# A change to a kernel

A Trainium2 kernel in raw Bass. Each change is traced through the code before it is run; then its result is given, and at the end why.

## The inputs

The reference program's inputs, by name, type and shape:

~~~text
L0_attn_a_inputs_q: float32 [8, 512, 256]
L0_attn_a_Wq: float32 [256, 256]
L0_attn_a_bq: float32 [256]
L0_attn_a_Wk: float32 [256, 256]
L0_attn_a_bk: float32 [256]
L0_attn_a_Wv: float32 [256, 256]
L0_attn_a_bv: float32 [256]
L0_attn_a_Wo: float32 [256, 256]
L0_attn_a_bo: float32 [256]
L0_attn_b_in_proj_w: float32 [1024, 256]
L0_attn_b_conv_w: float32 [512, 512, 4]
L0_attn_b_conv_b: float32 [512]
L0_attn_b_dt_w: float32 [512, 512]
L0_attn_b_dt_b: float32 [512]
L0_attn_b_A_log: float32 [512, 16]
L0_attn_b_D: float32 [512]
L0_attn_b_B_w: float32 [16, 512]
L0_attn_b_C_w: float32 [16, 512]
L0_attn_b_out_w: float32 [256, 512]
L0_ffn_Wr: float32 [256, 8]
L0_ffn_br: float32 [8]
L0_ffn_W1: float32 [8, 256, 512]
L0_ffn_b1: float32 [8, 512]
L0_ffn_W2: float32 [8, 512, 256]
L0_ffn_b2: float32 [8, 256]
~~~

## The kernel

This version passes the check below. Parts that the changes do not touch are left out, as marked.

~~~python
from contextlib import ExitStack
import concourse.bass as bass
from concourse import mybir
P = 128
BATCH, SEQ, D = 8, 512, 256
TOK = BATCH * SEQ
NCH = TOK // P
CPB = SEQ // P
KD = D // P
HEAD = 16
HPT = P // HEAD
E, HID = 8, 512
KH = HID // P
# ... lines 14 to 19 stand in the diff
F32R = mybir.dt.float32r
I32 = mybir.dt.int32
U32 = mybir.dt.uint32
ALU = mybir.AluOpType
ACT = mybir.ActivationFunctionType
AX = mybir.AxisListType
ds = bass.DynSlice
# ... lines 27 to 44 left out
AT_BANKS = ((6, 0, 3), (7, 3, 3), (1, 6, 2))
C_ID, C_TRI, C_ONE, C_BLK = 0, P, 2 * P, 3 * P
C_RST = 4 * P
C_THR = C_RST + E * NCH
# ... lines 49 to 55 stand in the diff
        def S(name):
            if name not in sems:
                sems[name] = ctx.enter_context(nc.semaphore(name))
# ... lines 59 to 68 stand in the diff
        blk = cst[:, C_BLK:C_BLK + P]
        heads = cst[:, C_BLK:C_BLK + P].rearrange("p (h m) -> p h m", h=HPT)[:, :, 0]
        tapw = sb("tapw", [P, TAPS, KD, DI])
        zw = sb("zw", [P, KD, DI])
        dtw = sb("dtw", [P, KI, DI])
        bcw = sb("bcw", [P, KI, 2 * NS])
        outw = sb("outw", [P, KI, D])
        a_neg = sb("a_neg", [P, KI, NS])
        mvec = sb("mvec", [P, 3, KI])
        far = sb("far", [P, KI * NS])
        far_sum = sb("far_sum", [P, 1])
        far_flag = sb("far_flag", [P, 1], I32)
        stack = sb("stack", [2 * 2 * NS, 2 * NS], F32R)
# ... lines 82 to 91 stand in the diff
                self.at = at
            def take(self, n):
                v = arena[:, self.at:self.at + n]
                self.at += n
                assert self.at <= AR, self.at
                return v
        fs = Space(0)
        w1 = fs.take(E * KD * HID).rearrange("p (e k h) -> p e k h", e=E, k=KD)
        w2 = fs.take(E * KH * D).rearrange("p (e k d) -> p e k d", e=E, k=KH)
        b2 = fs.take(E * D).rearrange("p (e d) -> p e d", e=E)
        FEED = fs.at
        s = Space(FEED)
        wqkv = s.take(KD * 3 * D).rearrange("p (k n) -> p k n", k=KD)
        wo = s.take(KD * D).rearrange("p (k n) -> p k n", k=KD)
        bkv = s.take(2 * D)
        bo = s.take(D)
        bq = s.take(KD)
        a_xn = s.take(CPB * D).rearrange("p (c d) -> p c d", c=CPB)
        a_xt = s.take(KD * SEQ).rearrange("p (k t) -> p k t", k=KD)
        a_eq = s.take(KD * SEQ).rearrange("p (k t) -> p k t", k=KD)
        a_rq = s.take(KD * SEQ).rearrange("p (k t) -> p k t", k=KD)
        a_qf = s.take(KD * SEQ).rearrange("p (k t) -> p k t", k=KD)
        a_k = s.take(CPB * D).rearrange("p (c d) -> p c d", c=CPB)
        a_ek = s.take(CPB * D).rearrange("p (c d) -> p c d", c=CPB)
        a_v = s.take(CPB * KD * (P + 1)).rearrange("p (c k n) -> p c k n", c=CPB, k=KD)
        a_kv = s.take(KD * (P + HPT)).rearrange("p (k n) -> p k n", k=KD)
# ... lines 118 to 127 stand in the diff
        r_mx, r_se, r_m2, r_pf = [s.take(NCH) for _ in range(4)]
        r_tl, r_te, r_ba = [s.take(E) for _ in range(3)]
        assert s.at <= AR - KI * (DI + D)
# ... lines 131 to 137 stand in the diff
        t_y = [s.take(D) for _ in range(2)]
        s = Space(AR - KI * (DI + D))
        cw = s.take(KI * DI).rearrange("p (k n) -> p k n", k=KI)
        ipw = s.take(KI * D).rearrange("p (k n) -> p k n", k=KI)
        s = Space(0)
        m_u, m_dt, m_sz = [[s.take(KI * SEQ).rearrange("p (k t) -> p k t", k=KI) for _ in range(2)]
                           for _ in range(3)]
        m_w = s.take(KI * SEQ).rearrange("p (k t) -> p k t", k=KI)
        m_xn = s.take(CPB * D).rearrange("p (c d) -> p c d", c=CPB)
        m_xt = s.take(KD * (SEQ + PAD)).rearrange("p (k t) -> p k t", k=KD)
        m_a = [s.take(KI * SEQ).rearrange("p (k t) -> p k t", k=KI) for _ in range(2)]
        m_b = [s.take(KI * SEQ).rearrange("p (k t) -> p k t", k=KI) for _ in range(4)]
        m_q = s.take(KI * SEQ).rearrange("p (k t) -> p k t", k=KI)
        m_y = s.take(KI * SEQ).rearrange("p (k t) -> p k t", k=KI)
# ... lines 152 to 159 stand in the diff
        def load_ffn(eng, r):
            for e in range(E):
                eng.dma_start(w1[:, e], T["W1"][e].rearrange("(k p) h -> p k h", p=P)).then_inc(S(f"ld_ffn{r}"), 16)
                eng.dma_start(w2[:, e], T["W2"][e].rearrange("(k p) d -> p k d", p=P)).then_inc(S(f"ld_ffn{r}"), 16)
            eng.dma_start(b2, T["b2"].partition_broadcast(P)).then_inc(S(f"ld_ffn{r}"), 16)
        LD_FFN = 16 * (2 * E + 1)
        @block.sync
        def _(sp):
            xin = T["x"].rearrange("b (c p) d -> p b c d", p=P)
            for b in range(BATCH):
                if b == 1:
                    sp.dma_start(cst[:, :], T["cst"]).then_inc(S("ld_cst"), 16)
                sp.dma_start(x[:, b * CPB:(b + 1) * CPB, :], xin[:, b]).then_inc(S(f"ld_x{min(b, 1)}"), 16)
            sp.wait_ge(S("ld_x1"), 16 * (BATCH - 1))
            load_ffn(sp, 0)
            sp.wait_ge(S("a_xupd"), BATCH)
            sp.wait_ge(S("xs_zeroed"), 16)
            sp.dma_start(ipw, T["ip_x"].rearrange("(k p) d -> p k d", p=P)).then_inc(S("ld_ipw"), 16)
            for k in range(TAPS):
                if k:
                    sp.wait_ge(S("tap_mm"), KD * k)
                sp.dma_start(cw, T["conv"][k].rearrange("(k p) d -> p k d", p=P)).then_inc(S(f"ld_cw{k}"), 16)
# ... lines 182 to 219 stand in the diff
                xv = x[:, ds(CPB * b, CPB) if not isinstance(b, int) else slice(CPB * b, CPB * b + CPB), :]
                g.tensor_tensor(xv, xv, bo.unsqueeze(1).to_broadcast([P, CPB, D]), ALU.add).then_inc(S("a_bias"), 1)
            g.wait_ge(S("ld_a"), 16 * 7)
            a_bias(0)
            with g.Fori(1, BATCH) as b:
                a_bias(b)
            def scatter(r):
                g.wait_ge(S(f"f{r}_pos"), 1)
                if r == 0:
# ... lines 229 to 258 stand in the diff
            def pairs(b):
                for p in range(NS // 2):
                    n = 2 * p
                    for st in (n, n + 1):
                        if st in POOL_C:
                            g.wait_ge(S("m_scan"), NS * b + st + 1)
                            g.wait_ge(S("m_cs"), NPC * b + pool_c(st) + 1)
                            g.tensor_tensor(m_b[st % 4], m_b[st % 4], m_c[pool_c(st) % 2].unsqueeze(1).to_broadcast([P, KI, SEQ]),
                                            ALU.mult).then_inc(S("m_cp"), 1)
                    g.wait_ge(S("m_c"), NVC * b + n + 2 - pool_c(n + 2))
                    g.wait_ge(S("m_cp"), NPC * b + pool_c(n + 2))
                    g.wait_ge(S("m_nsum"), (NS // 2) * b + p)
                    g.tensor_tensor(m_q, m_b[n % 4], m_b[(n + 1) % 4], ALU.add).then_inc(S("m_q"), 1)
            pairs(0)
# ... lines 273 to 280 stand in the diff
            a.dma_start(wqkv[:, :, D:2 * D], T["Wk"].rearrange("(k p) n -> p k n", p=P)).then_inc(S("ld_a"), 16)
            a.dma_start(wqkv[:, :, 2 * D:3 * D], T["Wv"].rearrange("(k p) n -> p k n", p=P)).then_inc(S("ld_a"), 16)
            a.dma_start(wo, T["Wo"].rearrange("(k p) n -> p k n", p=P)).then_inc(S("ld_a"), 16)
            a.dma_start(bkv, T["bkv"].partition_broadcast(P)).then_inc(S("ld_a"), 16)
            a.dma_start(bo, T["bo"].partition_broadcast(P)).then_inc(S("ld_a"), 16)
            a.dma_start(bq, T["bq"]).then_inc(S("ld_a"), 16)
            a.dma_start(wr[:, :, :], T["Wr"].rearrange("(k p) e -> p k e", p=P)).then_inc(S("ld_r"), 16)
            a.dma_start(br[:, :], T["br"].partition_broadcast(P)).then_inc(S("ld_r"), 16)
            a.dma_start(b1t[:, :, :], T["b1"]).then_inc(S("ld_r"), 16)
            a.wait_ge(S("ld_x1"), 16 * (BATCH - 1))
            for dst, name in ((zw, "zw"), (dtw, "dtw"), (bcw, "bcw"), (outw, "outw")):
                a.dma_start(dst[:, :, :], T[name].rearrange("(k p) n -> p k n", p=P)).then_inc(S("ld_m"), 16)
            a.dma_start(a_neg[:, :, :], T["A_log"]).then_inc(S("ld_m"), 16)
            a.dma_start(mvec[:, :, :], T["mvec"]).then_inc(S("ld_m"), 16)
            def xt_copy(b):
                a.wait_ge(S("a_tr"), b + 1)
                if not (isinstance(b, int) and b == 0):
# ... lines 298 to 301 left out
            def attention(b, before, more):
                a.wait_ge(S("a_q"), b + 1)
                if not (isinstance(b, int) and b == 0):
                    a.wait_ge(S("a_qf"), b)
                for k in range(KD):
                    a.activation(a_eq[:, k, :], ps[2 + k][:, :], ACT.Exp, bias=bq[:, k:k + 1])
                    last = a.activation(a_rq[:, k, :], ps[2 + k][:, :], ACT.Relu, bias=bq[:, k:k + 1])
# ... lines 309 to 312 left out
                if not (isinstance(b, int) and b == 0):
                    a.wait_ge(S("a_kf"), b)
                a.activation(a_ek, a_k, ACT.Exp).then_inc(S("a_ek"), 1)
                if more:
# ... lines 317 to 331 left out
            def feed(r):
                for b in range(BATCH):
                    a.wait_ge(S(f"f{r}_tr"), b + 1)
# ... lines 335 to 338 left out
                    last.then_inc(S(f"f{r}_xt"), 1)
# ... lines 340 to 352 left out
                def xt(par, n):
                    a.wait_ge(S(f"f{r}_tr{par}"), n + 1)
                    a.wait_ge(S(f"f{r}_h{par}"), n)
                    a.activation(t_xt[par], ps[par][:, 0:KD * P].rearrange("p (k t) -> p k t", k=KD), ACT.Copy)\
                        .then_inc(S(f"f{r}_xt{par}"), 1)
                def relu(e, par, n):
                    a.wait_ge(S(f"f{r}_ht{par}"), n + 1)
                    a.wait_ge(S(f"f{r}_ymm{par}"), n)
                    for k in range(KH):
                        last = a.activation(t_ht[par][:, k, :], ps[4 + par][:, k * P:(k + 1) * P], ACT.Relu,
                                            bias=b1t[:, row(e), k:k + 1].rearrange("p a b -> p (a b)"))
# ... lines 364 to 367 left out
                H = TILES // 2
# ... lines 369 to 371 left out
                def turn(i, more):
                    relu(expert(2 * i), 0, i)
                    xt(0, i + 1)
                    relu(expert(2 * i + 1), 1, i)
                    if more:
                        xt(1, i + 1)
# ... lines 378 to 383 left out
            def m_xtcopy(n):
                a.wait_ge(S("m_tr"), n + 1)
# ... lines 386 to 405 left out
            def m_sigmoid(n, par):
                a.wait_ge(S("m_th"), KI * n + KI)
                a.activation(m_dt[par], m_dt[par], ACT.Copy, bias=0.5, scale=0.5).then_inc(S("m_dt0"), 1)
# ... lines 409 to 421 left out
            def m_scan(b, par, more):
                def decays(st):
                    n = NS * b + st
                    if not (isinstance(b, int) and n < 2):
# ... lines 426 to 431 left out
                for st in range(NS):
# ... lines 433 to 437 left out
                    a.activation(m_b[st % 4], m_b[st % 4], ACT.Copy, bias=1e-6).then_inc(S("m_eps"), 1)
                    if st in POOL_C:
                        a.wait_ge(S("m_cb"), n + 1)
                        i = pool_c(st)
                        if not (isinstance(b, int) and NPC * b + i < 2):
                            a.wait_ge(S("m_cp"), NPC * b + i - 1)
                        a.activation(m_c[i % 2], ps[3][:, :], ACT.Copy).then_inc(S("m_cs"), 1)
                    if st == 0:
                        m_zevac(b, par, KI - 1)
# ... lines 447 to 453 stand in the diff
            m_scan(0, 0, True)
            with a.Fori(0, (BATCH - 2) // 2) as i:
                m_scan(2 * i + 1, 1, True)
                m_scan(2 * i + 2, 0, True)
# ... lines 458 to 460 left out
        def _(v):
            chain = S("v_chain")
            count = [0]
            def link(ins):
                count[0] += 1
                ins.then_inc(chain, 1)
                v.wait_ge(chain, count[0])
            def row_stats(c):
                return v.bn_stats(out=stats[:, row(c), :].rearrange("p a s -> p (a s)"),
                                  in_=x[:, row(c), :].rearrange("p a d -> p (a d)"))
            def layer_norm_scales(lo=0, hi=NCH):
                me, m2e, mo, m2o = [stats[:, lo:hi, i] for i in (1, 2, 4, 5)]
                d, q, var, t = [w[:, lo:hi] for w in nw]
                v.tensor_tensor(d, me, mo, ALU.subtract)
                v.tensor_tensor(q, me, mo, ALU.add)
                link(v.tensor_tensor(t, m2e, m2o, ALU.add))
                v.tensor_scalar(mean[:, lo:hi], q, 0.5, None, ALU.mult)
                link(v.tensor_scalar(var, t, 1.0 / D, LN_EPS, ALU.mult, ALU.add))
                link(v.tensor_tensor(q, d, d, ALU.mult))
                link(v.scalar_tensor_tensor(out=d, in0=q, scalar=0.25, in1=var, op0=ALU.mult, op1=ALU.add))
                y = rstd[:, lo:hi]
                link(v.tensor_scalar(y.bitcast(I32), d.bitcast(I32), -0.5, 1597463007.0, ALU.mult, ALU.add))
                for _ in range(4):
                    link(v.tensor_tensor(q, y, y, ALU.mult))
                    link(v.scalar_tensor_tensor(out=t, in0=q, scalar=-0.5, in1=d, op0=ALU.mult, op1=ALU.mult))
                    link(v.scalar_tensor_tensor(out=y, in0=t, scalar=1.5, in1=y, op0=ALU.add, op1=ALU.mult))
            def ln_apply(out, c):
                return v.tensor_scalar(out, x[:, row(c), :].rearrange("p a d -> p (a d)"), mean[:, row(c)],
                                       rstd[:, row(c)], ALU.subtract, ALU.mult)
            def first_stats(lo, hi):
                for c in range(lo, hi):
                    last = row_stats(c)
                link(last)
                layer_norm_scales(lo, hi)
# ... lines 495 to 500 left out
            def a_kvbias(b):
                if not (isinstance(b, int) and b == 0):
                    v.wait_ge(S("a_kvmm"), b)
                for c in range(CPB):
# ... lines 505 to 507 left out
                    v.tensor_tensor(a_k[:, c, :], ps[4 + c % 2][:, 0:D], bkv[:, 0:D], ALU.add).then_inc(S("a_kb"), 1)
# ... lines 509 to 514 left out
            def a_normalise(b):
# ... lines 516 to 524 left out
                v.reciprocal(a_nr, a_nr).then_inc(S("a_nrec"), 1)
# ... lines 526 to 539 left out
            def a_mask(b):
                v.wait_ge(S("a_kvmm"), b + 1)
                for k in range(KD):
                    g = ps[4][:, k * (P + 1):(k + 1) * (P + 1)]
                    v.tensor_tensor(a_kv[:, k, 0:P], g[:, 0:P], blk, ALU.mult)
                    last = v.tensor_scalar(a_kv[:, k, P:P + HPT], heads, g[:, P:P + 1], None, ALU.mult)
                last.then_inc(S("a_mask"), 1)
            def a_update(b):
                v.wait_ge(S("a_ymm"), b + 1)
                v.wait_ge(S("a_bias"), b + 1)
                for h in range(2):
                    c = CPB * b + 2 * h
                    xv = x[:, ds(c, 2) if not isinstance(b, int) else slice(c, c + 2), :]
                    last = v.tensor_tensor(xv, ps[6 + h][:, :].rearrange("p (c d) -> p c d", c=2), xv, ALU.add)
                last.then_inc(S("a_xadd"), 1)
                v.wait_ge(S("a_xadd"), b + 1)
                for c in range(CPB):
                    last = row_stats(CPB * b + c)
                last.then_inc(S("a_xupd"), 1)
            def attention(b, before, more):
                if more:
# ... lines 561 to 570 left out
            first_stats(0, CPB)
            a_norm(0)
            v.wait_ge(S("ld_x1"), 16 * (BATCH - 1))
            first_stats(CPB, NCH)
            v.wait_ge(S("ld_a"), 16 * 7)
            v.wait_ge(S("ld_cst"), 16)
            v.wait_ge(S("a_vone"), 1)
            attention(0, False, True)
            with v.Fori(1, BATCH - 1) as b:
                attention(b, True, True)
            attention(BATCH - 1, True, False)
            a_normalise(BATCH - 1)
            a_update(BATCH - 1)
            v.wait_ge(S("xs_zeroed"), 16)
# ... lines 585 to 594 stand in the diff
                tot, cum = r_tot.rearrange(ec, e=E), r_cum.rearrange(ec, e=E)
                v.wait_ge(S("ld_r"), 16 * 3)
                v.wait_ge(S(f"f{r}_lgmm"), BATCH)
                v_log = ps[7][:, 0:NCH * E].rearrange(ce, e=E)
                link(v.tensor_tensor(lg, v_log, br[:, :].unsqueeze(1).to_broadcast([P, NCH, E]), ALU.add))
                link(v.tensor_reduce(r_mx, lg, AX.X, ALU.max))
                top = r_mx.unsqueeze(2).to_broadcast([P, NCH, E])
                link(v.tensor_tensor(eq, lg, top, ALU.is_equal))
                v.tensor_tensor(lg, lg, top, ALU.subtract).then_inc(S(f"f{r}_lg"), 1)
                link(v.tensor_tensor(eq, eq, cst[:, C_DESC:C_DESC + E].unsqueeze(1).to_broadcast([P, NCH, E]), ALU.mult))
                link(v.tensor_reduce(r_m2, eq, AX.X, ALU.max))
                v.tensor_tensor(oh, eq, r_m2.unsqueeze(2).to_broadcast([P, NCH, E]), ALU.is_equal)\
# ... lines 607 to 613 stand in the diff
                                          op0=ALU.mult, op1=ALU.add))
                link(v.tensor_tensor(r_cmp.rearrange(ec, e=E), cum[:, :, NCH - 1:NCH].to_broadcast([P, E, NCH]),
                                     cst[:, C_THR:C_THR + NCH].unsqueeze(1).to_broadcast([P, E, NCH]), ALU.is_gt))
                link(v.tensor_reduce(r_tl, r_cmp.rearrange(ec, e=E), AX.X, ALU.add))
                link(v.tensor_tensor_scan(out=r_te, data0=ones[:, 0:E], data1=r_tl, initial=0.0,
                                          op0=ALU.mult, op1=ALU.add))
                v.tensor_tensor(r_ba, r_te, r_tl, ALU.subtract)
                link(v.tensor_tensor(cum, cum, tot, ALU.subtract))
                link(v.tensor_scalar(r_ba, r_ba, float(P), -1.0, ALU.mult, ALU.add))
                link(v.tensor_tensor(cum, cum, r_ba.unsqueeze(2).to_broadcast([P, E, NCH]), ALU.add))
                link(v.tensor_tensor(pm, ps[5][:, 0:NCH * E].rearrange(ce, e=E), r_cum.rearrange("p (e c) -> p c e", e=E),
                                     ALU.add))
                link(v.tensor_tensor(pm, pm, oh, ALU.mult))
                link(v.tensor_reduce(r_pf, pm, AX.X, ALU.add))
                v.tensor_copy(pos[:, :], r_pf)
                c2 = r_cmp2.rearrange("p (j e) -> p j e", e=E)
                link(v.tensor_tensor(c2, cst[:, C_IOTA:C_IOTA + 40].unsqueeze(2).to_broadcast([P, 40, E]),
                                     r_te.unsqueeze(1).to_broadcast([P, 40, E]), ALU.is_ge))
                link(v.tensor_reduce(r_te40, c2, AX.X, ALU.add))
                v.tensor_scalar(tile_e[:, :], r_te40, float(E - 1), None, ALU.min).then_inc(S(f"f{r}_pos"), 1)
                def hid(par, n):
# ... lines 635 to 685 stand in the diff
                v.wait_ge(S("m_dt1"), n + 1)
                v.tensor_tensor(m_w, m_dt[par], m_u[par], ALU.mult).then_inc(S("m_w"), 1)
            def m_bclo(n, par):
                v.wait_ge(S("m_bchi"), n + 1)
                v.tensor_tensor(m_bc[par][2 * NS:4 * NS, :], ps[0][0:2 * NS, :], m_bc[par][0:2 * NS, :].bitcast(F32),
                                ALU.subtract).then_inc(S("m_bclo"), 1)
            def m_gate(n, par, o):
                v.wait_ge(S("m_zth"), KI * n + o + 1)
                v.scalar_tensor_tensor(out=m_sz[par][:, o, :], in0=m_sz[par][:, o, :], scalar=1.0,
                                       in1=ps[Z_BANK[o]][:, :], op0=ALU.add, op1=ALU.mult).then_inc(S("m_sz"), 1)
            def m_final(b, par):
                v.wait_ge(S("m_nsum"), (NS // 2) * (b + 1))
                v.wait_ge(S("m_sz"), KI * (b + 1))
                for k in range(KI):
                    last = v.scalar_tensor_tensor(out=m_y[:, k, :], in0=m_u[par][:, k, :], scalar=mvec[:, 2, k:k + 1],
                                                  in1=ps[4 + k][:, :], op0=ALU.mult, op1=ALU.add)
                last.then_inc(S("m_y0"), 1)
                v.wait_ge(S("m_y0"), b + 1)
                v.scalar_tensor_tensor(out=m_y, in0=m_y, scalar=0.5, in1=m_sz[par], op0=ALU.mult, op1=ALU.mult)\
                    .then_inc(S("m_y"), 1)
            def m_update(b, h):
                v.wait_ge(S("m_omm"), 2 * b + h + 1)
                c = CPB * b + 2 * h
                xv = x[:, ds(c, 2) if not isinstance(c, int) else slice(c, c + 2), :]
                v.tensor_tensor(xv, ps[h][:, :].rearrange("p (c d) -> p c d", c=2), xv, ALU.add)\
# ... lines 711 to 714 left out
                for c in range(CPB):
                    last = row_stats(CPB * b + c)
                last.then_inc(S("m_stat"), 1)
            def m_db(b, par, st):
# ... lines 719 to 722 left out
                elif not (isinstance(b, int) and b == 0):
# ... lines 724 to 726 left out
            def m_scan(b, par, before, more, clip):
                def scan(st):
# ... lines 729 to 734 left out
                    v.tensor_tensor_scan(out=bt, data0=m_a[st % 2].rearrange("p k t -> p (k t)"), data1=bt,
                                         initial=0.0, op0=ALU.mult, op1=ALU.add).then_inc(S("m_scan"), 1)
# ... lines 737 to 740 left out
                def c_product(st):
# ... lines 742 to 744 left out
                    v.tensor_tensor(m_b[st % 4], m_b[st % 4], ps[3][:, :].unsqueeze(1).to_broadcast([P, KI, SEQ]),
                                    ALU.mult).then_inc(S("m_c"), 1)
                def others(st):
                    if st == 0:
                        if more:
                            m_norm(b + 1)
# ... lines 751 to 755 left out
                    if more and st == NS - 2:
                        m_dtw(b + 1, 1 - par)
                        m_bclo(b + 1, 1 - par)
                    if more and st in GATE_AT:
                        m_gate(b + 1, 1 - par, GATE_AT.index(st))
                for st in range(0, NS, 2):
# ... lines 762 to 771 left out
                    elif more:
# ... lines 773 to 776 left out
            def m_all(clip):
                m_scan(0, 0, False, True, clip)
                with v.Fori(0, (BATCH - 2) // 2) as i:
# ... lines 780 to 786 stand in the diff
            m_bclo(0, 0)
            m_gate(0, 0, 2)
            v.wait_ge(S("m_w"), 1)
# ... lines 790 to 800 left out
        def _(t):
            def turned(bank, src, k, n):
                return t.transpose(bank, src[:, k * P:(k + 1) * P], ident)
            def a_turn(b):
                t.wait_ge(S("a_xn"), b + 1)
                if not (isinstance(b, int) and b == 0):
                    t.wait_ge(S("a_xt"), b)
                for k in range(KD):
                    for c in range(CPB):
                        last = turned(ps[k][:, c * P:(c + 1) * P], a_xn[:, c, :], k, c)
# ... lines 811 to 818 left out
            def a_keyvalue(b):
                for c in range(CPB):
                    if c >= 2:
                        t.wait_ge(S("a_kb"), CPB * b + c - 1)
                    for k in range(KD):
                        last = t.matmul(ps[4 + c % 2][:, :], a_xt[:, k, c * P:(c + 1) * P], wqkv[:, k, D:3 * D],
                                        start=(k == 0), stop=(k == KD - 1))
                    last.then_inc(S("a_kvp"), 1)
            def a_attend(b):
# ... lines 828 to 831 left out
                for bank, u0, n in AT_BANKS:
                    for u in range(u0, u0 + n):
                        c, k = u // KD, u % KD
                        at = (u - u0) * (P + HPT)
# ... lines 836 to 852 left out
            def a_out(b):
                t.wait_ge(S("a_ot"), b + 1)
                for c in range(CPB):
                    for k in range(KD):
                        last = t.matmul(ps[6 + c // 2][:, (c % 2) * D:(c % 2) * D + D], a_ot[:, k, c * P:(c + 1) * P],
                                        wo[:, k, :], start=(k == 0), stop=(k == KD - 1))
                last.then_inc(S("a_ymm"), 1)
            def attention(b, before, more):
# ... lines 861 to 867 left out
                if more:
                    a_turn(b + 1)
                a_kvmm(b)
            t.wait_ge(S("ld_cst"), 16)
# ... lines 872 to 875 left out
            with t.Fori(1, BATCH - 1) as b:
# ... lines 877 to 881 left out
            def feed(r):
# ... lines 883 to 887 left out
                for b in range(BATCH):
                    t.wait_ge(S(f"f{r}_xn"), b + 1)
                    if b >= 2:
# ... lines 891 to 897 stand in the diff
                logits(r, BATCH - 1)
                t.wait_ge(S(f"f{r}_oh"), 1)
                t.matmul(ps[5][:, 0:NCH * E], tri, r_oh, start=True, stop=True)
                t.matmul(ps[6][:, 0:NCH * E], ones, r_oh, start=True, stop=True).then_inc(S(f"f{r}_rank"), 1)
                if r == 0:
                    t.wait_ge(S("ld_ipw"), 16)
                    for k in range(TAPS):
                        t.wait_ge(S(f"ld_cw{k}"), 16)
                        for d in range(KD):
# ... lines 907 to 909 left out
                            for c in range(KI):
                                last = t.matmul(ps[n % 2][:, :], ipw[:, c, d * P:(d + 1) * P], cw[:, c, :],
                                                start=(c == 0), stop=(c == KI - 1))
# ... lines 913 to 922 stand in the diff
                                        min_val=0, max_val=E - 1)
                def first(j, par, n):
                    e = expert(j)
                    t.wait_ge(S(f"f{r}_xt{par}"), n + 1)
# ... lines 927 to 932 left out
                def turn_hidden(par, n):
                    t.wait_ge(S(f"f{r}_hc{par}"), n + 1)
                    t.wait_ge(S(f"f{r}_relu{par}"), n)
                    for k in range(KH):
                        last = turned(ps[4 + par][:, k * P:(k + 1) * P], t_h[par], k, 0)
                    last.then_inc(S(f"f{r}_ht{par}"), 1)
                def second(j, par, n):
                    e = expert(j)
                    t.wait_ge(S(f"f{r}_relu{par}"), n + 1)
                    t.wait_ge(S(f"f{r}_y{par}"), n)
                    for k in range(KH):
                        last = t.matmul(ps[6 + par][:, 0:D], t_ht[par][:, k, :],
                                        w2[:, row(e), k, :].rearrange("p a h -> p (a h)"),
                                        start=(k == 0), stop=(k == KH - 1))
                    last.then_inc(S(f"f{r}_ymm{par}"), 1)
                H = TILES // 2
# ... lines 949 to 953 left out
                def turn(i, more):
                    turn_hidden(0, i)
                    first(2 * i + 1, 1, i)
                    tr(0, i + 1)
                    second(2 * i, 0, i)
                    turn_hidden(1, i)
                    first(2 * i + 2, 0, i + 1)
                    if more:
                        tr(1, i + 1)
                    second(2 * i + 1, 1, i)
# ... lines 964 to 969 left out
            def logits(r, b):
                t.wait_ge(S(f"f{r}_xt"), b + 1)
# ... lines 972 to 978 left out
            def m_turn(n):
                t.wait_ge(S("m_xn"), n + 1)
# ... lines 981 to 984 left out
                last.then_inc(S("m_tr"), 1)
# ... lines 986 to 1071 left out
            def m_scan(b, par, before, more):
                m_par[0] = 1 - par
                for q in range(2 * NS):
# ... lines 1075 to 1092 left out
                    if more:
                        m_pre(b + 1, q)
                    if more and q == 2 * NS - 1:
                        spread_b(b + 1, 1 - par, 1)
            t.wait_ge(S("m_far"), 1)
            t.matmul(ps[7][:, 0:1], ones, far_sum[:, :], start=True, stop=True).then_inc(S("m_farsum"), 1)
# ... lines 1099 to 1105 left out
            with t.Fori(0, (BATCH - 2) // 2) as i:
# ... lines 1107 to 1113 left out
def kernel(**inputs):
    import numpy as np
# ... lines 1116 to 1118 left out
    def a(name):
        return np.asarray(inputs[name])
    def cols(v):
        return v.reshape(-1, P).T
    cst = np.zeros((P, C_ALL), np.float32)
    i = np.arange(P)
    cst[:, C_ID:C_ID + P] = i[:, None] == i
    cst[:, C_TRI:C_TRI + P] = i[:, None] <= i
    cst[:, C_ONE:C_ONE + P] = 1
    cst[:, C_BLK:C_BLK + P] = i[:, None] // HEAD == i // HEAD
    cst[:, C_RST:C_RST + E * NCH] = np.arange(E * NCH) % NCH != 0
# ... lines 1130 to 1135 stand in the diff
        "cst": cst,
        "x": a("L0_attn_a_inputs_q"),
        "Wq": a("L0_attn_a_Wq"), "Wk": a("L0_attn_a_Wk"), "Wv": a("L0_attn_a_Wv"), "Wo": a("L0_attn_a_Wo"),
        "bq": cols(a("L0_attn_a_bq")),
        "bkv": np.concatenate([a("L0_attn_a_bk"), a("L0_attn_a_bv")]),
# ... lines 1141 to 1145 left out
        "zw": a(B + "in_proj_w")[DI:2 * DI].T,
        "conv": a(B + "conv_w").transpose(2, 1, 0),
        "dtw": a(B + "dt_w").T,
        "bcw": np.concatenate([a(B + "B_w"), a(B + "C_w")]).T,
        "outw": a(B + "out_w").T,
        "A_log": a(B + "A_log").reshape(KI, P, NS).transpose(1, 0, 2),
        "mvec": np.stack([cols(a(B + "conv_b")), cols(a(B + "dt_b")), cols(a(B + "D"))], 1),
    }
    nc = bacc.Bacc("TRN2", target_bir_lowering=False, num_devices=1)
    T, feed = {}, {}
    for name, v in arrays.items():
        v = np.ascontiguousarray(v)
        feed[f"in_{name}"] = v
        T[name] = nc.dram_tensor(f"in_{name}", v.shape, mb.dt.from_np(v.dtype), kind="ExternalInput").ap()
    T["out"] = nc.dram_tensor("out_x", (BATCH, SEQ, D), mb.dt.float32, kind="ExternalOutput").ap()
    build(nc, T)
    r = run(nc, [feed], core_ids=[0])
    return r.results[0]["out_x"]
~~~

## The check

Each version is built for the chip and then run in the instruction-level simulator with its race detector on. The run must end, and the outputs must be finite and agree with the reference within bounds. A version can fail by a data race, a semaphore race, a deadlock, NaN or inf, wrong values, a read of memory that it has not written, or a refusal by the build. The simulator fills memory that was never written with NaN and refuses most reads of bytes that still belong to an earlier tile.

## Change 1, to the kernel above

~~~diff
--- before.py
+++ after.py
@@ -14,6 +14,7 @@
 DI, NS, TAPS = 512, 16, 4
 KI = DI // P
 TILES = NCH + E - 1
+TURNS = TILES // 2
 PAD = TAPS - 1
 LN_EPS, NORM_EPS = 1e-5, 1e-6
 F32 = mybir.dt.float32
@@ -49,7 +50,10 @@
 C_DESC = C_THR + NCH
 C_IOTA = C_DESC + E
 C_STK = C_IOTA + 40
-C_ALL = C_STK + 32
+C_TOK = C_STK + 32
+C_ALL = C_TOK + NCH
+X_MEAN, X_RSTD, X_PMAX, X_TOK = D, D + 1, D + 2, D + 3
+XW = D + 4
 def build(nc, T):
     with ExitStack() as ctx:
         sems = {}
@@ -59,10 +63,11 @@
             return sems[name]
         def sb(name, shape, dt=F32):
             return ctx.enter_context(nc.sbuf_tensor(name, shape, dt))
-        x = sb("x", [P, NCH, D])
+        x_all = sb("x", [P, NCH, XW])
+        x = x_all[:, :, 0:D]
+        mean, rstd, pmax = [x_all[:, :, i] for i in (X_MEAN, X_RSTD, X_PMAX)]
         cst = sb("cst", [P, C_ALL])
         stats = sb("stats", [P, NCH, 6])
-        mean, rstd = sb("mean", [P, NCH]), sb("rstd", [P, NCH])
         nw = [sb(f"nw{i}", [P, NCH]) for i in range(4)]
         ident = cst[:, C_ID:C_ID + P]
         tri, ones = cst[:, C_TRI:C_TRI + P], cst[:, C_ONE:C_ONE + P]
@@ -82,10 +87,9 @@
         wr = sb("wr", [P, KD, E])
         br = sb("br", [P, E])
         b1t = sb("b1t", [P, E, KH])
-        pmax = sb("pmax", [P, NCH])
         pos = sb("pos", [P, NCH], U32)
         tile_e = sb("tile_e", [P, 40], I32)
-        AR = 34000
+        AR = 33900
         arena = sb("arena", [P, AR])
         class Space:
             def __init__(self, at):
@@ -118,10 +122,9 @@
         a_nr = s.take(CPB * KD * HPT)
         a_o = s.take(CPB * D).rearrange("p (c d) -> p c d", c=CPB)
         a_ot = s.take(KD * SEQ).rearrange("p (k t) -> p k t", k=KD)
-        zeros = s.take(D)
+        pad = s.take(XW)
         s = Space(FEED)
-        f_xn = s.take(NCH * D).rearrange("p (c d) -> p c d", c=NCH)
-        f_gather = f_xn
+        f_xn = [s.take(CPB * D).rearrange("p (c d) -> p c d", c=CPB) for _ in range(2)]
         tail = s.at
         f_xt = [s.take(KD * SEQ).rearrange("p (k t) -> p k t", k=KD) for _ in range(2)]
         r_lg, r_eq, r_ex, r_oh, r_pm, r_tot, r_cum, r_cmp = [s.take(NCH * E) for _ in range(8)]
@@ -131,7 +134,8 @@
         s = Space(tail)
         r_cmp2, r_te40 = s.take(40 * E), s.take(40)
         s = Space(tail)
-        t_x = [s.take(D) for _ in range(2)]
+        t_x = [s.take(XW) for _ in range(4)]
+        t_n = [s.take(D) for _ in range(2)]
         t_xt = [s.take(KD * P).rearrange("p (k t) -> p k t", k=KD) for _ in range(2)]
         t_h = [s.take(HID) for _ in range(2)]
         t_ht = [s.take(HID).rearrange("p (k t) -> p k t", k=KH) for _ in range(2)]
@@ -152,8 +156,8 @@
         m_c = [s.take(SEQ) for _ in range(2)]
         m_bc = [sb(f"m_bc{i}", [4 * NS, SEQ], F32R) for i in range(2)]
         ps = [ctx.enter_context(nc.psum_tensor(f"ps{i}", [P, 512], F32)) for i in range(8)]
-        xs = nc.dram_tensor("sorted_rows", (TILES * P, D), F32, kind="Internal").ap()
-        ys = [nc.dram_tensor(f"sorted_results{r}", (TILES * P, D), F32, kind="Internal").ap() for r in range(2)]
+        xs = nc.dram_tensor("sorted_rows", (TILES * P, XW), F32, kind="Internal").ap()
+        x_mid = nc.dram_tensor("residual", (TOK + 1, D), F32, kind="Internal").ap()
         block = ctx.enter_context(nc.Block())
         def row(c):
             return ds(c, 1) if not isinstance(c, int) else slice(c, c + 1)
@@ -182,38 +186,47 @@
             def tiles_loop(r):
                 def at(j):
                     return xs[j * P:(j + 1) * P] if isinstance(j, int) else xs[ds(j * P, P)]
-                def load(j, par):
-                    sp.dma_start(t_x[par], at(j)).then_inc(S(f"f{r}_x{par}"), 16)
-                H = TILES // 2
+                def load(k, kpar, par):
+                    j = 2 * k + par
+                    if not (isinstance(k, int) and k < 2):
+                        sp.wait_ge(S(f"f{r}_st{par}"), 16 * (k - 1))
+                    sp.dma_start(t_x[2 * kpar + par], at(j)).then_inc(S(f"f{r}_x{2 * kpar + par}"), 16)
                 sp.wait_ge(S(f"f{r}_scat"), 16 * NCH)
-                load(0, 0)
-                load(1, 1)
-                def turn(i, more):
-                    sp.wait_ge(S(f"f{r}_tr0"), i + 1)
-                    load(2 * i + 2, 0)
-                    if more:
-                        sp.wait_ge(S(f"f{r}_tr1"), i + 1)
-                        load(2 * i + 3, 1)
-                turn(0, True)
-                with sp.Fori(1, H - 1) as i:
-                    turn(i, True)
-                turn(H - 1, False)
+                for k in (0, 1):
+                    load(k, k, 0)
+                    load(k, k, 1)
+                with sp.Fori(1, (TURNS - 1) // 2) as i:
+                    for kpar in range(2):
+                        load(2 * i + kpar, kpar, 0)
+                        load(2 * i + kpar, kpar, 1)
+                load(TURNS - 1, 0, 0)
+                load(TURNS - 1, 0, 1)
+                load(TURNS, 1, 0)
             tiles_loop(0)
+            sp.wait_ge(S("f0_st0"), 16 * (TURNS + 1))
+            sp.wait_ge(S("f0_st1"), 16 * TURNS)
+            for b in range(BATCH):
+                sp.dma_start(x[:, b * CPB:(b + 1) * CPB, :],
+                             x_mid[b * SEQ:(b + 1) * SEQ].rearrange("(c p) d -> p c d", p=P))\
+                    .then_inc(S(f"ld_mid{min(b, 1)}"), 16)
             sp.wait_ge(S("m_xupd"), 2 * BATCH)
             load_ffn(sp, 1)
             tiles_loop(1)
-            out = T["out"].rearrange("b (c p) d -> p b c d", p=P)
-            for b in range(BATCH):
-                sp.wait_ge(S("f1_xupd"), b + 1)
-                sp.dma_start(out[:, b], x[:, b * CPB:(b + 1) * CPB, :]).then_inc(S("out_done"), 16)
-            sp.wait_ge(S("out_done"), 16 * BATCH)
+            sp.wait_ge(S("f1_st0"), 16 * (TURNS + 1))
+            sp.wait_ge(S("f1_st1"), 16 * TURNS)
         @block.gpsimd
         def _(g):
             g.memset(a_v[:, :, :, P:P + 1], 1.0).then_inc(S("a_vone"), 1)
-            g.memset(zeros, 0.0).then_inc(S("zero"), 1)
+            g.memset(pad, 0.0).then_inc(S("zero"), 1)
             g.wait_ge(S("zero"), 1)
+            g.wait_ge(S("ld_cst"), 16)
+            g.tensor_copy(x_all[:, :, X_TOK:X_TOK + 1].bitcast(U32), cst[:, C_TOK:C_TOK + NCH].unsqueeze(2))\
+                .then_inc(S("tok"), 1)
+            g.tensor_scalar(pad[:, X_TOK:X_TOK + 1].bitcast(U32), pad[:, X_TOK:X_TOK + 1], float(TOK), None, ALU.add)\
+                .then_inc(S("tok"), 1)
+            g.wait_ge(S("tok"), 2)
             g.wait_ge(S("ld_x1"), 16 * (BATCH - 1))
-            g.dma_start(xs.rearrange("(n p) d -> p n d", p=P), zeros.unsqueeze(1).to_broadcast([P, TILES, D]))\
+            g.dma_start(xs.rearrange("(n p) d -> p n d", p=P), pad.unsqueeze(1).to_broadcast([P, TILES, XW]))\
                 .then_inc(S("xs_zeroed"), 16)
             def a_bias(b):
                 g.wait_ge(S("a_xn"), b + 1)
@@ -229,30 +242,32 @@
                     g.wait_ge(S("xs_zeroed"), 16)
                 for c in range(NCH):
                     g.indirect_dma_start(out=xs, out_offset=bass.IndirectOffsetOnAxis(ap=pos[:, c:c + 1], axis=0),
-                                         in_=f_xn[:, c, :], in_offset=None).then_inc(S(f"f{r}_scat"), 16)
-            def store_tiles(r):
-                def store(j, par, n):
-                    g.wait_ge(S(f"f{r}_y{par}"), n)
-                    g.dma_start(ys[r][j * P:(j + 1) * P] if isinstance(j, int) else ys[r][ds(j * P, P)],
-                                t_y[par]).then_inc(S(f"f{r}_st{par}"), 16)
-                H = TILES // 2
-                store(0, 0, 1)
-                store(1, 1, 1)
-                with g.Fori(1, H) as i:
-                    store(2 * i, 0, i + 1)
-                    store(2 * i + 1, 1, i + 1)
-                store(TILES - 1, 0, H + 1)
-            def gather(r):
-                g.wait_ge(S(f"f{r}_st0"), 16 * (TILES - TILES // 2))
-                g.wait_ge(S(f"f{r}_st1"), 16 * (TILES // 2))
-                for c in range(NCH):
-                    g.indirect_dma_start(out=f_gather[:, c, :], out_offset=None, in_=ys[r],
-                                         in_offset=bass.IndirectOffsetOnAxis(ap=pos[:, c:c + 1], axis=0))\
-                        .then_inc(S(f"f_g{c // CPB}"), 16)
+                                         in_=x_all[:, c, :], in_offset=None).then_inc(S(f"f{r}_scat"), 16)
+            def send_tiles(r):
+                def store(k, kpar, par):
+                    g.wait_ge(S(f"f{r}_y{par}"), k + 1)
+                    place = t_x[2 * kpar + par][:, X_TOK:X_TOK + 1].bitcast(U32)
+                    if r == 0:
+                        g.indirect_dma_start(out=x_mid, out_offset=bass.IndirectOffsetOnAxis(ap=place, axis=0),
+                                             in_=t_y[par], in_offset=None).then_inc(S(f"f{r}_st{par}"), 16)
+                    else:
+                        g.indirect_dma_start(out=T["out"].rearrange("b s d -> (b s) d"),
+                                             out_offset=bass.IndirectOffsetOnAxis(ap=place, axis=0), in_=t_y[par],
+                                             in_offset=None, bounds_check=TOK - 1, oob_is_err=False)\
+                            .then_inc(S(f"f{r}_st{par}"), 16)
+                for k in (0, 1):
+                    store(k, k, 0)
+                    store(k, k, 1)
+                with g.Fori(1, (TURNS - 1) // 2) as i:
+                    for kpar in range(2):
+                        store(2 * i + kpar, kpar, 0)
+                        store(2 * i + kpar, kpar, 1)
+                store(TURNS - 1, 0, 0)
+                store(TURNS - 1, 0, 1)
+                store(TURNS, 1, 0)
             scatter(0)
-            store_tiles(0)
-            gather(0)
-            g.wait_ge(S("f0_xupd"), BATCH)
+            send_tiles(0)
+            g.wait_ge(S("m_stat0"), 1)
             for a in m_a:
                 g.memset(a[:, :, 0:1], 0.0).then_inc(S("m_zero"), 1)
             g.memset(m_xt[:, :, 0:PAD], 0.0).then_inc(S("m_zero"), 1)
@@ -273,8 +288,7 @@
             with g.Fori(1, BATCH) as b:
                 pairs(b)
             scatter(1)
-            store_tiles(1)
-            gather(1)
+            send_tiles(1)
         @block.scalar
         def _(a):
             a.dma_start(wqkv[:, :, 0:D], T["Wq"].rearrange("(k p) n -> p k n", p=P)).then_inc(S("ld_a"), 16)
@@ -447,7 +461,7 @@
                     if more:
                         m_pre(b + 1, 1 - par, st)
             a.wait_ge(S("m_zero"), 3)
-            a.wait_ge(S("f0_xupd"), BATCH)
+            a.wait_ge(S("m_stat0"), 1)
             a.wait_ge(S("m_aexp"), 3)
             for st in range(NS):
                 m_pre(0, 0, st)
@@ -585,10 +599,12 @@
             def feed(r, updated, n_updated):
                 v.wait_ge(S(updated), n_updated)
                 layer_norm_scales()
-                for c in range(NCH):
-                    last = ln_apply(f_xn[:, c, :], c)
-                    if c % CPB == CPB - 1:
-                        last.then_inc(S(f"f{r}_xn"), 1)
+                for b in range(BATCH):
+                    if b >= 2:
+                        v.wait_ge(S(f"f{r}_tr"), b - 1)
+                    for c in range(CPB):
+                        last = ln_apply(f_xn[b % 2][:, c, :], CPB * b + c)
+                    last.then_inc(S(f"f{r}_xn"), 1)
                 ce = "p (c e) -> p c e"
                 lg, eq, ex, oh, pm, cmp_ = [q.rearrange(ce, e=E) for q in (r_lg, r_eq, r_ex, r_oh, r_pm, r_cmp)]
                 ec = "p (e c) -> p e c"
@@ -607,7 +623,8 @@
                     .then_inc(S(f"f{r}_oh"), 1)
                 v.wait_ge(S(f"f{r}_ex"), 1)
                 link(v.tensor_reduce(r_se, ex, AX.X, ALU.add))
-                link(v.reciprocal(pmax[:, :], r_se))
+                link(v.reciprocal(r_mx, r_se))
+                link(v.tensor_copy(pmax, r_mx))
                 v.wait_ge(S(f"f{r}_rank"), 1)
                 link(v.tensor_copy(tot, ps[6][:, 0:NCH * E].rearrange("p (c e) -> p e c", e=E)))
                 link(v.tensor_tensor_scan(out=r_cum, data0=cst[:, C_RST:C_RST + E * NCH], data1=r_tot, initial=0.0,
@@ -635,51 +652,70 @@
                     v.wait_ge(S(f"f{r}_h{par}"), n + 1)
                     v.wait_ge(S(f"f{r}_ht{par}"), n)
                     v.tensor_copy(t_h[par], ps[2 + par][:, :]).then_inc(S(f"f{r}_hc{par}"), 1)
-                def res(j, par, n):
+                def norm(k, n, kpar, par):
+                    tx = t_x[2 * kpar + par]
+                    v.wait_ge(S(f"f{r}_x{2 * kpar + par}"), 16 * (n + 1))
+                    if not (isinstance(k, int) and k == 0):
+                        v.wait_ge(S(f"f{r}_tr{par}"), k)
+                    v.tensor_scalar(t_n[par], tx[:, 0:D], tx[:, X_MEAN:X_MEAN + 1], tx[:, X_RSTD:X_RSTD + 1],
+                                    ALU.subtract, ALU.mult).then_inc(S(f"f{r}_n{par}"), 1)
+                def bias(k, par):
+                    j = 2 * k + par
                     e = v.value_load(tile_e[0:1, ds(j, 1)] if not isinstance(j, int) else tile_e[0:1, j:j + 1],
                                      min_val=0, max_val=E - 1)
-                    v.wait_ge(S(f"f{r}_ymm{par}"), n + 1)
-                    v.wait_ge(S(f"f{r}_st{par}"), 16 * n)
+                    v.wait_ge(S(f"f{r}_ymm{par}"), k + 1)
+                    if not (isinstance(k, int) and k == 0):
+                        v.wait_ge(S(f"f{r}_st{par}"), 16 * k)
                     v.tensor_tensor(t_y[par], ps[6 + par][:, 0:D], b2[:, row(e), :].rearrange("p a d -> p (a d)"), ALU.add)\
-                        .then_inc(S(f"f{r}_y{par}"), 1)
-                H = TILES // 2
+                        .then_inc(S(f"f{r}_yb{par}"), 1)
+                def result(k, kpar, par):
+                    tx = t_x[2 * kpar + par]
+                    v.wait_ge(S(f"f{r}_yb{par}"), k + 1)
+                    v.scalar_tensor_tensor(out=t_y[par], in0=t_y[par], scalar=tx[:, X_PMAX:X_PMAX + 1], in1=tx[:, 0:D],
+                                           op0=ALU.mult, op1=ALU.add).then_inc(S(f"f{r}_y{par}"), 1)
                 v.wait_ge(S(f"ld_ffn{r}"), LD_FFN)
                 v.wait_ge(S(f"f{r}_pos"), 1)
+                norm(0, 0, 0, 0)
+                norm(0, 0, 0, 1)
                 hid(0, 0)
-                def turn(i):
-                    hid(1, i)
-                    res(2 * i, 0, i)
-                    hid(0, i + 1)
-                    res(2 * i + 1, 1, i)
-                turn(0)
-                with v.Fori(1, H) as i:
-                    turn(i)
-                res(TILES - 1, 0, H)
-                for b in range(BATCH):
-                    v.wait_ge(S(f"f_g{b}"), 16 * CPB * (r + 1))
-                    for c in range(CPB * b, CPB * b + CPB):
-                        last = v.scalar_tensor_tensor(out=x[:, c, :], in0=f_gather[:, c, :], scalar=pmax[:, c:c + 1],
-                                                      in1=x[:, c, :], op0=ALU.mult, op1=ALU.add)
-                    if r == 0:
-                        link(last)
-                        for c in range(CPB * b, CPB * b + CPB):
-                            last = row_stats(c)
-                    last.then_inc(S(f"f{r}_xupd"), 1)
+                def turn(k, n, kpar):
+                    norm(k + 1, n, 1 - kpar, 0)
+                    hid(1, k)
+                    bias(k, 0)
+                    if not (isinstance(k, int) and k == TURNS - 1):
+                        norm(k + 1, n, 1 - kpar, 1)
+                    result(k, kpar, 0)
+                    hid(0, k + 1)
+                    bias(k, 1)
+                    result(k, kpar, 1)
+                turn(0, 0, 0)
+                with v.Fori(1, (TURNS - 1) // 2) as i:
+                    turn(2 * i - 1, i, 1)
+                    turn(2 * i, i, 0)
+                turn(TURNS - 2, (TURNS - 1) // 2, 1)
+                turn(TURNS - 1, (TURNS - 1) // 2, 0)
+                bias(TURNS, 0)
+                result(TURNS, 1, 0)
             feed(0, "a_xupd", BATCH)
-            v.wait_ge(S("f0_xupd"), BATCH)
-            v.wait_ge(S("m_zero"), 3)
+            v.wait_ge(S("ld_mid0"), 16)
+            for c in range(CPB):
+                last = row_stats(c)
+            link(last)
+            layer_norm_scales(0, CPB)
             v.tensor_copy(stack[:, :], cst[0:4 * NS, C_STK:C_STK + 2 * NS]).then_inc(S("m_stack"), 1)
-            layer_norm_scales()
+            v.tensor_copy(nw[0][:, 0:1], ones[:, 0:1]).then_inc(S("m_stat0"), 1)
+            def m_norm(n):
+                if not (isinstance(n, int) and n == 0):
+                    v.wait_ge(S("m_tr"), n)
+                for c in range(CPB):
+                    last = ln_apply(m_xn[:, c, :], CPB * n + c)
+                last.then_inc(S("m_xn"), 1)
+            m_norm(0)
             v.wait_ge(S("m_aexp"), 3)
             link(v.tensor_scalar(far[:, :], a_neg[:, :, :].rearrange("p k s -> p (k s)"), -5.0, None, ALU.is_lt))
             v.tensor_reduce(far_sum[:, :], far[:, :], AX.X, ALU.add).then_inc(S("m_far"), 1)
             v.wait_ge(S("m_farsum"), 1)
             link(v.tensor_copy(far_flag[:, :], ps[7][:, 0:1]))
-            def m_norm(n):
-                v.wait_ge(S("m_tr"), n)
-                for c in range(CPB):
-                    last = ln_apply(m_xn[:, c, :], CPB * n + c)
-                last.then_inc(S("m_xn"), 1)
             def m_dtw(n, par):
                 v.wait_ge(S("m_dt0"), n + 1)
                 v.tensor_scalar(m_dt[par], m_dt[par], 1e-4, 1.0, ALU.max, ALU.min).then_inc(S("m_dt1"), 1)
@@ -780,7 +816,9 @@
                     m_scan(2 * i + 1, 1, True, True, clip)
                     m_scan(2 * i + 2, 0, True, True, clip)
                 m_scan(BATCH - 1, 1, True, False, clip)
-            m_norm(0)
+            v.wait_ge(S("m_zero"), 3)
+            v.wait_ge(S("ld_mid1"), 16 * (BATCH - 1))
+            first_stats(CPB, NCH)
             m_gate(0, 0, 0)
             m_gate(0, 0, 1)
             m_dtw(0, 0)
@@ -891,7 +929,7 @@
                         t.wait_ge(S(f"f{r}_xt"), b - 1)
                     for k in range(KD):
                         for c in range(CPB):
-                            last = turned(ps[2 * (b % 2) + k][:, c * P:(c + 1) * P], f_xn[:, CPB * b + c, :], k, c)
+                            last = turned(ps[2 * (b % 2) + k][:, c * P:(c + 1) * P], f_xn[b % 2][:, c, :], k, c)
                     last.then_inc(S(f"f{r}_tr"), 1)
                     if b:
                         logits(r, b - 1)
@@ -913,10 +951,11 @@
                             last.then_inc(S("tap_mm"), 1)
                     t.wait_ge(S("tapw"), TAPS * KD)
                 def tr(par, n):
-                    t.wait_ge(S(f"f{r}_x{par}"), 16 * (n + 1))
-                    t.wait_ge(S(f"f{r}_xt{par}"), n)
+                    t.wait_ge(S(f"f{r}_n{par}"), n + 1)
+                    if not (isinstance(n, int) and n == 0):
+                        t.wait_ge(S(f"f{r}_xt{par}"), n)
                     for k in range(KD):
-                        last = turned(ps[par][:, k * P:(k + 1) * P], t_x[par], k, 0)
+                        last = turned(ps[par][:, k * P:(k + 1) * P], t_n[par], k, 0)
                     last.then_inc(S(f"f{r}_tr{par}"), 1)
                 def expert(j):
                     return t.value_load(tile_e[0:1, ds(j, 1)] if not isinstance(j, int) else tile_e[0:1, j:j + 1],
@@ -1130,6 +1169,7 @@
     cst[:, C_THR:C_THR + NCH] = np.arange(NCH) * P
     cst[:, C_DESC:C_DESC + E] = E - np.arange(E)
     cst[:, C_IOTA:C_IOTA + 40] = np.arange(40)
+    cst[:, C_TOK:C_TOK + NCH] = np.arange(NCH) * P + i[:, None]
     cst[:, C_STK:C_STK + 32] = i[:, None] % 32 == np.arange(32)
     B = "L0_attn_b_"
     arrays = {
~~~

### Trace

1. Diff in order.
- Constants: `TURNS = TILES // 2`, a `C_TOK` block in `cst`, `XW = D + 4`.
- `x_all` [P, 32, 260] holds x, mean, rstd, pmax and a token column. Three small tensors go, and AR falls to 33900.
- `pad` replaces `zeros`. `f_xn` becomes two batch buffers. `t_x` has four slots of 260, and `t_n` is new.
- `xs` widens to 260. `ys` goes, and `x_mid` (TOK + 1 rows) is new.
- sync: `load(k, kpar, par)` with `st` waits and semaphores `x0..x3`, then `ld_mid0/1` reloads. The output stores go.
- gpsimd: token column and pad row, scatter of full rows, `send_tiles` scattering results to `x_mid` or `out`. The gathers go.
- scalar: waits `m_stat0` instead of `f0_xupd`.
- vector: double-buffered `f_xn`; `norm`, `bias`, `result`; stats split round `ld_mid0/1`; `m_norm(0)` moved up.
- tensor: transposes read `f_xn[b % 2]` and `t_n`. Host: `C_TOK` values.

2. Space. Outside the arena: x grows 128 floats, cst 32, and the small tensors give back 96. The arena gives back 100. Net is -36 floats, or 144 bytes less per partition. Attention space: FEED = 8192 + 8192 + 2048 = 18432, and the takes up to `a_ot` are 13402, plus 260 for pad, giving 32094 <= 33900. Tile space: tail = 18432 + 2048 = 20480, plus 1040 + 512 + 512 + 1024 + 1024 + 512 = 25104. The asserts hold.

3. Overlays. `cw` now starts at 30828, over `a_ot` (30810 to 31834) and `pad` (31834 to 32094). sync waits `a_xupd` = 8 and `xs_zeroed` = 16 before loading, so both are finished. `t_x` at 20480 covers `f_xt`. Its load waits for `f_scat` = 512, which follows `f_pos`, hence the end of the router. Closed.

4. `f_xn` ring. For b = 2, `v.wait_ge(S(f"f{r}_tr"), b - 1)` asks for tr >= 1, so batch 0 has been transposed. For b = 7 it asks for 6, so batch 5 is out of buffer 1. Closed.

5. Who writes the extra columns before the scatter? The token column is written by gpsimd itself, waited by `tok` = 2. mean and rstd come from linked operations, pmax from `link(v.tensor_copy(pmax, r_mx))`, and all precede `f_pos`. The token write can run while the x loads are in flight, but it touches column 259 and those loads touch 0..255, so the bytes are disjoint. `r_mx` is no longer needed as `top`, because the `f_ex` wait comes after the subtraction. Closed.

6. Slot and count arithmetic. TILES = 39, TURNS = 19. The loops run i = 1..8. sync loads k = 0, 1, then 2..17, then 18 (slots 0, 1), then 19 par 0 (slot 2), which is tile 38. Vector: turn(0) norms k = 1 with n = 0. Middle i = 4: turn(7, 4, 1) norms k = 8, slot 0, n = 4, waiting 80, and the fifth load of that slot is k = 8. End: turn(18, 9, 0) norms k = 19, slot 2, n = 9, waiting 160. Slot 2 has k = 1, 3, ..., 19, ten loads. Closed.

7. Slot reuse. load(2) waits `st0` >= 16, so store 0, the last reader of its token column, is complete. Could store 1 supply part of those 16? Store 1 needs `y0` = 2, and bias(1) waits `st0` >= 16 before it. One store per parity is in flight, so each full count belongs to one DMA. The Trainium skill's DMA page warns about two DMAs in flight sharing one semaphore; here the bias wait prevents that.

8. Can the order block? In turn 0 vector issues norm(1, par 0), waiting `tr0` = 1, then hid(1, 0), then bias(0, 0). Tensor does turn_hidden(0), first(1), tr(0, 1), which needs `n0` = 2, already supplied, then second(0). Then norm(1, par 1) is issued, and tensor's tr(1, 1) comes after second(0). norm(2, par 0) in turn 1 needs load 2, hence store 0, hence result(0, 0), issued in turn 0. The last turn skips the par 1 norm, matching 19 odd tiles. No cycle. In-place `t_y` is guarded by `yb`.

9. Round 0 result. sync waits `st0` = 320 and `st1` = 304, exactly 20 and 19 stores, then reloads x. Token c * 128 + p matches the layout `(c p)`, and every token is written once. Vector waits `ld_mid0`, takes stats, then signals `m_stat0`. All arena users of round 0 finished before the stores did, so the memsets by gpsimd and `m_norm(0)` are safe. `first_stats(CPB, NCH)` waits `ld_mid1` = 112 ahead of the scans, and `m_zero` is awaited there too. Remaining waits on `f0_xupd` in omitted lines cannot be judged.

10. What do padding slots do? `pad` has token 4096 and zeros, so each unused slot in round 0 sends its row to `x_mid` row 4096. 39 * 128 - 4096 = 896 slots do this, from several tiles. Stores of par 0 and par 1 can both be in flight and write row 4096 with nothing ordering them. Nobody reads that row, so values are unharmed. Whether the detector follows indirect addresses row by row is not shown: 32 scatters to `xs` also run unordered, but on unique rows. This is a possible data race.

11. What do padding slots hold in round 1? `xs` receives `pad` once, before `xs_zeroed`, and `scatter(1)` writes only 4096 of 4992 rows. No line refills it between rounds. A slot used in round 0 and unused in round 1 still holds the round 0 row: old x, mean, rstd, pmax and a real token number below 4096. Example: expert 0 has 520 tokens in round 0 and 505 in round 1. Slots 505..511 are then padding in tile 3 but hold old tokens.

12. Does a filter stop them? `bounds_check=TOK - 1, oob_is_err=False` drops only token 4096. A stale slot with token t passes and writes `out[t]` with old x plus scaled expert output. The true row of t is written from another slot. If the true slot is in an earlier tile, the stale row tends to land last and stands. Before the change the stale results sat in `ys` and the gather by `pos` never read them; that protection is gone. The number of padding slots is fixed at 896, but which slots they are follows the expert counts. Round 1 routes an x changed by the block between, so they should differ.

13. Are stale results finite? The old rows are finite, so no NaN follows. The wrong rows miss the whole update of the middle block and the second feed-forward on the right input, well beyond rounding. Stores of stale and true rows from neighbouring tiles could also be unordered writes.

14. Weighing. The ring counts, space and phase hand-offs close. The fault that rests on printed lines alone is the stale token number in `xs` in round 1, which overwrites output rows with old values. The unordered writes to row 4096 would come earlier, but only if the detector resolves indirect rows on one queue. The forecast is wrong values, with a data race as the second possibility.

Verdict before the run: it gives wrong values (chance of passing: 10 in 100).

### Result

The version failed with a data race.

~~~text
RaceCondition: Single-core race (core 0)
WRITE(residual) without proper synchronization with prior op WRITE(residual) that updates f0_st0 to 240, but this WRITE only waited on f0_st0 >= 224. Both are SDMA packets (numbered per (queue, engine) ring, over the whole run, in the order their producers registered them): prior is packets on SWDGE queue 0 (qPoolDynamic) engines 8,9,10,11,12,13,14,15 (#61 on engine 0); current is packets on SWDGE queue 0 (qPoolDynamic) engines 9,10,11,12,13,14,15 (#62 on engine 0): the two DMAs spray these bytes over their engines differently (or the simulator does not know which engine moves which byte of on [cut]
Prior Instruction I-414 :  PL DMACopy out=[dt.float32@residual_set:[[256, 4097], [1, 256]]] in=[dt.float32@arena_set+24592:[[33900, 128], [1, 256]], dt.uint32@arena_set+20739:[[33900, 128], [1, 1]], R[Pool_last_index_412]] queue=qPoolDynamic mode=Copy oob_is_err=True cce_op=AluOpType.bypass single_packet=False ant_dge_precooked=False  update:S[f0_st0]+=16
Current Instruction I-418 :  PL DMACopy out=[dt.float32@residual_set:[[256, 4097], [1, 256]]] in=[dt.float32@arena_set+24848:[[33900, 128], [1, 256]], dt.uint32@arena_set+20999:[[33900, 128], [1, 1]], R[Pool_last_index_416]] queue=qPoolDynamic mode=Copy oob_is_err=True cce_op=AluOpType.bypass single_packet=False ant_dge_precooked=False  update:S[f0_st1]+=16
~~~

## Trying a fix

Step 10 found it. The message's f0_st0 to 240 is the par 0 store of k = 14, I-414; I-418 is its par 1 neighbour, both writing residual row 4096. The repair drops padding rows in round 0 too. Steps 11 and 12's stale rows get a separate, pad-filled table.

~~~diff
--- before.py
+++ after.py
@@ -157,5 +157,5 @@
         m_bc = [sb(f"m_bc{i}", [4 * NS, SEQ], F32R) for i in range(2)]
         ps = [ctx.enter_context(nc.psum_tensor(f"ps{i}", [P, 512], F32)) for i in range(8)]
-        xs = nc.dram_tensor("sorted_rows", (TILES * P, XW), F32, kind="Internal").ap()
+        xs = [nc.dram_tensor(f"sorted_rows{r}", (TILES * P, XW), F32, kind="Internal").ap() for r in range(2)]
         x_mid = nc.dram_tensor("residual", (TOK + 1, D), F32, kind="Internal").ap()
         block = ctx.enter_context(nc.Block())
@@ -178,5 +178,5 @@
             load_ffn(sp, 0)
             sp.wait_ge(S("a_xupd"), BATCH)
-            sp.wait_ge(S("xs_zeroed"), 16)
+            sp.wait_ge(S("xs_zeroed"), 32)
             sp.dma_start(ipw, T["ip_x"].rearrange("(k p) d -> p k d", p=P)).then_inc(S("ld_ipw"), 16)
             for k in range(TAPS):
@@ -186,5 +186,5 @@
             def tiles_loop(r):
                 def at(j):
-                    return xs[j * P:(j + 1) * P] if isinstance(j, int) else xs[ds(j * P, P)]
+                    return xs[r][j * P:(j + 1) * P] if isinstance(j, int) else xs[r][ds(j * P, P)]
                 def load(k, kpar, par):
                     j = 2 * k + par
@@ -227,6 +227,9 @@
             g.wait_ge(S("tok"), 2)
             g.wait_ge(S("ld_x1"), 16 * (BATCH - 1))
-            g.dma_start(xs.rearrange("(n p) d -> p n d", p=P), pad.unsqueeze(1).to_broadcast([P, TILES, XW]))\
-                .then_inc(S("xs_zeroed"), 16)
+            for i, rows in enumerate(xs):
+                if i:
+                    g.wait_ge(S("xs_zeroed"), 16 * i)
+                g.dma_start(rows.rearrange("(n p) d -> p n d", p=P), pad.unsqueeze(1).to_broadcast([P, TILES, XW]))\
+                    .then_inc(S("xs_zeroed"), 16)
             def a_bias(b):
                 g.wait_ge(S("a_xn"), b + 1)
@@ -240,7 +243,7 @@
                 g.wait_ge(S(f"f{r}_pos"), 1)
                 if r == 0:
-                    g.wait_ge(S("xs_zeroed"), 16)
+                    g.wait_ge(S("xs_zeroed"), 32)
                 for c in range(NCH):
-                    g.indirect_dma_start(out=xs, out_offset=bass.IndirectOffsetOnAxis(ap=pos[:, c:c + 1], axis=0),
+                    g.indirect_dma_start(out=xs[r], out_offset=bass.IndirectOffsetOnAxis(ap=pos[:, c:c + 1], axis=0),
                                          in_=x_all[:, c, :], in_offset=None).then_inc(S(f"f{r}_scat"), 16)
             def send_tiles(r):
@@ -250,5 +253,6 @@
                     if r == 0:
                         g.indirect_dma_start(out=x_mid, out_offset=bass.IndirectOffsetOnAxis(ap=place, axis=0),
-                                             in_=t_y[par], in_offset=None).then_inc(S(f"f{r}_st{par}"), 16)
+                                             in_=t_y[par], in_offset=None, bounds_check=TOK - 1, oob_is_err=False)\
+                            .then_inc(S(f"f{r}_st{par}"), 16)
                     else:
                         g.indirect_dma_start(out=T["out"].rearrange("b s d -> (b s) d"),
@@ -596,5 +600,5 @@
             a_normalise(BATCH - 1)
             a_update(BATCH - 1)
-            v.wait_ge(S("xs_zeroed"), 16)
+            v.wait_ge(S("xs_zeroed"), 32)
             def feed(r, updated, n_updated):
                 v.wait_ge(S(updated), n_updated)
~~~

Token 4096 exceeds TOK - 1, so no store writes row 4096, and real tokens stay unique. Round 1 has its own table, whose unused slots keep the pad row. On-chip space and the number of semaphores are unchanged; the second fill waits for the first, and the waits before scatter and before cw overwrites pad ask for 32. The risks are that the detector still counts dropped rows, and that a left-out line names xs or waits on f0_xupd. Chance of passing: 77 in 100.

The patched version passed the check.

The run confirms that dropping token 4096 in round 0 and giving each round a table leaves nothing the check objects to; the patched version was not run on a chip. Stores of both parities still overlap, on distinct rows: a cure. The second table was not tested alone. The second fill waiting for the first is order beyond need, since the later waits ask for both counts. The spare row of `x_mid` is now idle and could go.

## Why change 1 failed

The deciding rule comes from the message: two writes of the same bytes need an order. The message names the tensor and not the row; that the row is 4096 follows from the printed lines, because the real tokens are unique. The Trainium skill's DMA page agrees that nothing orders DMAs across engines, and says that a row repeated within one scatter keeps one writer's data. Before the change each store wrote its own tile of `ys`, so no two shared a row. No printed line reads row 4096, so this race spoils nothing on a chip.

The trace in hindsight. Step 10 found the cause, "Stores of par 0 and par 1 can both be in flight and write row 4096 with nothing ordering them", but step 14 ranked it below wrong values, "only if the detector resolves indirect rows". That doubt was fair, but it could be narrowed: the kernel before the change passed with 32 scatters to `xs` unordered on unique rows, so a detector that charges the whole tensor for each scatter was already ruled out. Step 14 was also wrong that only the stale rows rest on printed lines alone: the shared row 4096 does too. Round 0 also runs before round 1, and the check lists a data race whether or not anyone reads the bytes. `S(f"f{r}_st{par}")` against `store(k, kpar, par)` showed before the run that no par 1 store waits for the par 0 store of the same k: through the bias waits it is ordered only after an earlier one.

Step 10 also missed that one scatter can name row 4096 many times, against the skill's rule that indices be unique within one DMA.

The stale round 1 slots of steps 11 to 13 are a second fault by the printed lines. No run showed it: the race came first, and the patched version mends both at once, by dropping the padding rows in round 0 and by giving each round its own padded table.

To carry over. When a scatter parks its padding on a dummy row, check whether two scatters in flight can both hit that row. The race check objects even if nothing reads it, and a fault in an earlier phase is met before a value error in a later one.
